# A change to a kernel

A Trainium2 kernel in Tile for eight cores. Each change is traced through the code before it is run; then its result is given, and at the end why.

## The inputs

From the reference program:

~~~python
kernel_name = 'mk_xattn_ffn_d1_seqx_r4_076a68'
~~~

The reference program's inputs, by name, type and shape, before any split over the cores:

~~~text
x: bfloat16 [4, 512, 1024]
ctx_4096: bfloat16 [4, 64, 1024]
L0_xattn_Wq: bfloat16 [1536, 1024]
L0_xattn_Wk: bfloat16 [384, 1024]
L0_xattn_Wv: bfloat16 [384, 1024]
L0_xattn_Wo: bfloat16 [1024, 1536]
L0_ffn_gate_w: bfloat16 [1024, 8]
L0_ffn_up_w: bfloat16 [1024, 2048]
L0_ffn_down_w: bfloat16 [2048, 1024]
L0_ffn_fc1_w: bfloat16 [1024, 512]
L0_ffn_fc2_w: bfloat16 [512, 1024]
L0_ffn_expert_w: bfloat16 [512, 512]
L0_ffn_ln_gamma: bfloat16 [1024]
L0_ffn_ln_beta: bfloat16 [1024]
~~~

## The kernel

This version passes the check below.

~~~python
from concourse import mybir
import concourse.bass as bass
from concourse.masks import make_identity
from concourse.replica_groups import get_cc_xor_peer_info
BF = mybir.dt.bfloat16
F32 = mybir.dt.float32
I32 = mybir.dt.int32
ALU = mybir.AluOpType
AF = mybir.ActivationFunctionType
POOL = mybir.EngineType.Pool
PE, SP = mybir.EngineType.PE, mybir.EngineType.SP
EPS = 1e-5
SCALE = 96.0 ** -0.5
ALL = [list(range(8))]
ARMS = 256
SAFE_LO, SAFE_HI = 1e-30, 1e30
def input_shard_spec():
    return {
        "x": (("core_a", "core_b"), "hbm", None),
        "ctx_4096": (("core_a", "core_b"), "hbm", None),
    }
def route(arm, xor):
    p = get_cc_xor_peer_info(arm.logical, xor, node_id_4=arm.node_id_4)
    return dict(pid=p.peer_pid, routing_id=p.peer_routing_id, dma_engine_mask=p.peer_dma_mask)
def kernel(tc, ins, outs):
    nc = tc.nc
    x, ctx = ins["x"], ins["ctx_4096"]
    Wq, Wk, Wv, Wo = (ins["L0_xattn_" + n] for n in ("Wq", "Wk", "Wv", "Wo"))
    gate_w, up_w, down_w, fc1_w, fc2_w, exp_w, gamma, beta = (
        ins["L0_ffn_" + n]
        for n in ("gate_w", "up_w", "down_w", "fc1_w", "fc2_w", "expert_w", "ln_gamma", "ln_beta")
    )
    out = outs[0]
    with (
        tc.sbuf_pool(name="w", bufs=1) as wp,
        tc.sbuf_pool(name="a", bufs=1) as ap,
        tc.sbuf_pool(name="t", bufs=2) as tp,
        tc.psum_pool(name="psb", bufs=2) as psb,
        tc.psum_pool(name="pss", bufs=4) as pss,
        tc.manual_schedule(engines={PE, SP}),
    ):
        wsrc = wp.tile([128, 512], BF, name="wsrc")
        nc.vector.memset(wsrc[:], 0.0)
        eps = wp.tile([128, 1], F32, name="eps")
        nc.vector.memset(eps[:], EPS)
        warm = pss.tile([128, 512], F32, name="sm")
        for _ in range(11):
            nc.tensor.matmul(warm[:], lhsT=wsrc[:, :128], rhs=wsrc[:], start=True, stop=True)
        wdst = wp.tile([128, 1], F32, name="wdst")
        nc.scalar.activation(wdst[:], eps[:], AF.Sqrt)
        xo = ap.tile([128, 2, 1024], BF, name="xo")
        for t in range(2):
            for n in range(2):
                cs = slice(n * 512, n * 512 + 512)
                (nc.sync if n == 0 else nc.scalar).dma_start(out=xo[:, t, cs], in_=x[0, t * 128 : t * 128 + 128, cs])
        hT = ap.tile([128, 8, 288], BF, name="hT")
        nc.sync.dma_start_transpose(out=hT[:, :, 256:288], in_=ctx[0])
        def load_T(w, rows, name, tag=None, width=None, cuts=()):
            n = w.shape[1] // 128
            full = wp.tile([128, width or n * rows], BF, name=name, tag=tag or name)
            t = full[:, : n * rows].rearrange("p (k r) -> p k r", r=rows)
            wfull[name] = full
            for a, b in zip((0,) + cuts, cuts + (rows,)):
                nc.sync.dma_start_transpose(out=t[:, :, a:b], in_=w[a:b, :])
                marks.append(t[0:1, 0, b - 1 : b])
            return t
        def load_N(w, name, pieces=1, tag=None):
            n = w.shape[0] // 128
            t = wp.tile([128, n, w.shape[1]], BF, name=name, tag=tag or name)
            for i in range(pieces):
                a, b = i * n // pieces, (i + 1) * n // pieces
                nc.sync.dma_start(out=t[:, a:b, :], in_=w[a * 128 : b * 128, :].rearrange("(k p) n -> p k n", p=128))
            return t
        wfull, marks = {}, []
        WkT = load_T(Wk, 384, "WkT")
        WvT = load_T(Wv, 384, "WvT")
        WqT = load_T(Wq, 1536, "WqT", tag="bigA", width=16384, cuts=(384, 768))
        ident = wp.tile([128, 128], BF, name="ident")
        make_identity(nc, ident[:])
        onef = wp.tile([128, 1], F32, name="onef")
        nc.vector.memset(onef[:], 1.0)
        ones = wp.tile([128, 128], BF, name="ones")
        nc.gpsimd.memset(ones[:], 1.0)
        V = nc.vector
        def rsqrt(var, r):
            nc.scalar.activation(r, var, AF.Sqrt, bias=eps[:, 0:1])
            V.reciprocal(r, r)
        def ln_stats(srcs):
            st = tp.tile([128, len(srcs), 6], F32, name="st")
            for i, s in enumerate(srcs):
                V.bn_stats(out=st[:, i, :], in_=s)
            mv = tp.tile([128, 2], F32, name="mv")
            V.bn_aggr(out=mv[:], in_=st[:].rearrange("p a b -> p (a b)"))
            r = tp.tile([128, 1], F32, name="r")
            rsqrt(mv[:, 1:2], r[:])
            return mv, r
        cnt = [0]
        def evac(o, i):
            cnt[0] += 1
            (nc.vector.tensor_copy if cnt[0] % 2 else nc.scalar.copy)(o, i)
        def ln(src):
            mv, r = ln_stats([src[:, :512], src[:, 512:]])
            xn = tp.tile([128, 1024], BF, name="xn")
            V.tensor_scalar(
                out=xn[:], in0=src, scalar1=mv[:, 0:1], scalar2=r[:, 0:1], op0=ALU.subtract, op1=ALU.mult
            )
            return xn
        def tr(xn, dst, cp=evac):
            for g in range(2):
                pt = pss.tile([128, 4, 128], BF, name="sm")
                for j in range(4):
                    nc.tensor.transpose(pt[:, j, :], xn[:, (4 * g + j) * 128 : (4 * g + j + 1) * 128], ident[:])
                cp(dst[:, 4 * g : 4 * g + 4, :], pt[:])
        for t in range(2):
            tr(ln(xo[:, t, :]), hT[:, :, t * 128 : (t + 1) * 128])
        PIECES = [(0, 0, 96, 0, 0), (0, 96, 32, 1, 0), (1, 0, 32, 1, 32), (1, 32, 32, 1, 64), (1, 64, 64, 2, 0),
                  (2, 0, 32, 2, 64), (2, 32, 32, 3, 0), (2, 64, 32, 3, 32), (2, 96, 32, 3, 64)]
        def proj96(WT, base, dst, n, w, dve):
            ps = pss.tile([128, 512], F32, name="sm")
            for k in range(8):
                nc.tensor.matmul(
                    ps[:, :n],
                    lhsT=WT[:, k, base + 128 * w : base + 128 * w + 128],
                    rhs=hT[:, k, 0:n],
                    start=(k == 0),
                    stop=(k == 7),
                )
            for tl, p0, c, h, d0 in PIECES:
                if tl == w:
                    (nc.vector.tensor_copy if h in dve else nc.scalar.copy)(dst[d0 : d0 + c, h, 0:n], ps[p0 : p0 + c, :n])
        kT = ap.tile([96, 4, 288], BF, name="kT")
        kO = ap.tile([96, 4, 288], BF, name="kO")
        vT = ap.tile([128, 2, 4, 97], BF, name="vT")
        vO = ap.tile([128, 2, 4, 97], BF, name="vO")
        vC = ap.tile([128, 4, 97], BF, name="vC")
        for w in range(3):
            proj96(WkT, 0, kT, 288, w, (0, 2))
        nc.gpsimd.memset(vT[:, :, :, 96:97], 1.0)
        nc.gpsimd.memset(vC[:], 0.0)
        for g in range(4):
            lo = 32 * (g % 2)
            nc.gpsimd.memset(vC[lo : lo + 32, g, 96:97], 1.0)
        for t in range(2):
            ps = pss.tile([128, 512], F32, name="sm")
            for k in range(8):
                nc.tensor.matmul(
                    ps[:, :384], lhsT=hT[:, k, t * 128 : (t + 1) * 128], rhs=WvT[:, k, :], start=(k == 0), stop=(k == 7)
                )
            evac(vT[:, t, :, 0:96], ps[:, :384].rearrange("p (h d) -> p h d", d=96))
        ps = pss.tile([128, 512], F32, name="sm")
        for k in range(8):
            for g in range(4):
                nc.tensor.matmul(
                    ps[32 * g : 32 * g + 32, :96],
                    lhsT=hT[:, k, 256:288],
                    rhs=WvT[:, k, 96 * g : 96 * g + 96],
                    start=(k == 0),
                    stop=(k == 7),
                    tile_position=(0, 32 * g),
                )
        for g in range(4):
            lo = 32 * (g % 2)
            evac(vC[lo : lo + 32, g, 0:96], ps[32 * g : 32 * g + 32, :96])
        nc.scalar.activation(wdst[0:96, :], kT[:, 3, 0:1], AF.Exp)
        for m in marks:
            nc.gpsimd.tensor_copy(kO[0:1, 0, 0:1], m[0:1])
        with tc.collective(replica_groups=ALL, shared_outs=[kO[:], vO[:], vC[64:128]], sems=2, alternate_barrier_sems=True) as cc:
            for arm in tc.SwitchCoreId([POOL], n=ARMS):
                r = route(arm, 1)
                n = r["dma_engine_mask"].bit_count()
                cc.remote_dma(kO[:], kT[:], remote_sem=cc.sems[0], **r)
                cc.remote_dma(vC[64:128], vC[0:64], remote_sem=cc.sems[1], **r)
                cc.remote_dma(vO[:], vT[:], remote_sem=cc.sems[1], **r)
                cc.wait_inc(cc.sems[0], n, acquire=[kO[:]])
                cc.wait_inc(cc.sems[1], 2 * n, acquire=[vO[:], vC[64:128]])
        wfull["WoT"] = wp.tile([128, 16384], BF, name="WoT", tag="bigB")
        WoT = wfull["WoT"][:, :12288].rearrange("p (k r) -> p k r", r=1024)
        nc.gpsimd.tensor_copy(WoT[0:1, 0, 0:1], kO[0:1, 0, 0:1])
        nc.gpsimd.tensor_copy(WoT[0:1, 0, 0:1], vO[0:1, 0, 0, 0:1])
        for a in (0, 512):
            nc.sync.dma_start_transpose(out=WoT[:, :, a : a + 512], in_=Wo[a : a + 512, :])
        nc.gpsimd.memset(wfull["WoT"][:, 12288:16384], 0.0)
        up = wp.tile([128, 8, 2048], BF, name="up")
        fc1 = wp.tile([128, 8, 512], BF, name="fc1")
        nc.sync.dma_start(out=fc1[:], in_=fc1_w[:, :].rearrange("(k p) n -> p k n", p=128))
        gw = load_N(gate_w, "gw")
        for i in range(2):
            nc.sync.dma_start(
                out=up[:, 4 * i : 4 * i + 4, :], in_=up_w[512 * i : 512 * i + 512, :].rearrange("(k p) n -> p k n", p=128)
            )
        ex = load_N(exp_w, "ex")
        fc2 = load_N(fc2_w, "fc2")
        gb = wp.tile([128, 2, 1024], BF, name="gb", tag="WvT")
        gam, bet = gb[:, 0, :], gb[:, 1, :]
        gs = {f: ap.tile([128, 1024 // f], BF, name="gs%d" % f) for f in (4,)}
        nc.sync.dma_start(out=gam, in_=gamma[:].unsqueeze(0).to_broadcast([128, 1024]))
        nc.sync.dma_start(out=bet, in_=beta[:].unsqueeze(0).to_broadcast([128, 1024]))
        for f, g in gs.items():
            n, w = 128 // f, 1024 // f
            for j in range(f):
                nc.sync.dma_start(
                    out=g[n * j : n * j + n, :], in_=gamma[w * j : w * j + w].unsqueeze(0).to_broadcast([n, w])
                )
        dn = load_N(down_w, "dn", 2, tag="bigA")
        qT = ap.tile([128, 16, 256], BF, name="qT")[0:96]
        oT = ap.tile([128, 12, 256], BF, name="oT")
        rcs = ap.tile([128, 32], F32, name="rcs")
        P, PT, OB = {}, {}, {}
        def Q(g, w):
            proj96(WqT, 384 * g, qT[:, 4 * g : 4 * g + 4, :], 256, w, ((0, 2), (0, 1, 2), range(4), range(4))[g])
        def S(g, t):
            if t % 2 == 0:
                P[g, t // 2] = tp.tile([128, 2, 1024], BF, name="P", bufs=6)
            src = kT if t < 2 else kO
            ps = psb.tile([128, 2, 512], F32, name="big")
            for j in range(2):
                nc.tensor.matmul(
                    ps[:, j, :],
                    lhsT=src[:, g, (t % 2) * 128 : (t % 2) * 128 + 128],
                    rhs=qT[:, 4 * g + 2 * j : 4 * g + 2 * j + 2, :],
                    start=True,
                    stop=True,
                )
            nc.scalar.activation(P[g, t // 2][:, t % 2, :], ps[:].rearrange("p a b -> p (a b)"), AF.Exp, scale=SCALE)
        def T(g0):
            pt = PT[g0] = PT[g0 + 1] = tp.tile([128, 1024], BF, name="pt")
            ps = psb.tile([128, 2, 512], F32, name="big")
            for j in range(2):
                for i in range(4):
                    g = g0 + i % 2
                    nc.tensor.matmul(
                        ps[32 * i : 32 * i + 32, j, :],
                        lhsT=(kT if i < 2 else kO)[:, g, 256:288],
                        rhs=qT[:, 4 * g + 2 * j : 4 * g + 2 * j + 2, :],
                        start=True,
                        stop=True,
                        tile_position=(0, 32 * i),
                    )
            nc.scalar.activation(pt[:], ps[:].rearrange("p a b -> p (a b)"), AF.Exp, scale=SCALE)
        def AV(g, q):
            ps = pss.tile([128, 512], F32, name="sm")
            for h in range(4):
                c0 = h * 256 + q * 128
                o = ps[:, h * 97 : h * 97 + 97]
                for t in range(4):
                    vv = (vT if t < 2 else vO)[:, t % 2, g, :]
                    nc.tensor.matmul(
                        o, lhsT=P[g, t // 2][:, t % 2, c0 : c0 + 128], rhs=vv, start=(t == 0), stop=False
                    )
                nc.tensor.matmul(o, lhsT=PT[g][:, c0 : c0 + 128], rhs=vC[:, g, :], start=False, stop=True)
            pv = ps[:, 0:388].rearrange("p (h d) -> p h d", d=97)
            rc = rcs[:, 8 * g + 4 * q : 8 * g + 4 * q + 4].unsqueeze(2)
            nc.vector.reciprocal(rc, pv[:, :, 96:97])
            ob = OB[g, q] = tp.tile([128, 384], BF, name="ob", bufs=3)
            nc.vector.tensor_tensor(
                out=ob[:].rearrange("p (h d) -> p h d", d=96),
                in0=pv[:, :, 0:96],
                in1=rc.to_broadcast([128, 4, 96]),
                op=ALU.mult,
            )
        def OT(g, q):
            pt2 = pss.tile([128, 3, 128], BF, name="sm")
            for j in range(3):
                nc.tensor.transpose(pt2[:, j, :], OB[g, q][:, 128 * j : 128 * j + 128], ident[:])
            V.tensor_copy(oT[:, 3 * g : 3 * g + 3, q * 128 : q * 128 + 128], pt2[:])
        Q(0, 0), Q(0, 1), Q(0, 2)
        Q(1, 0), Q(1, 1), S(0, 0), Q(1, 2), S(0, 1)
        Q(2, 0), Q(2, 1), S(1, 0), Q(2, 2), S(1, 1), Q(3, 0)
        T(0), S(0, 2), Q(3, 1), S(0, 3), Q(3, 2), S(1, 2), AV(0, 0), S(1, 3), AV(0, 1), OT(0, 0)
        S(2, 0), OT(0, 1), AV(1, 0), S(2, 1), S(2, 2), AV(1, 1), S(2, 3), OT(1, 0), T(2), OT(1, 1)
        S(3, 0), AV(2, 0), S(3, 1), AV(2, 1), S(3, 2), OT(2, 0), S(3, 3), OT(2, 1)
        okm = ap.tile([128, 2, 32], F32, name="okm")
        bad = ap.tile([1, 1], I32, name="bad")
        def guard():
            V.tensor_scalar(out=okm[:, 0, :], in0=rcs[:], scalar1=SAFE_LO, scalar2=None, op0=ALU.is_gt)
            V.scalar_tensor_tensor(
                out=okm[:, 1, :], in0=rcs[:], scalar=SAFE_HI, in1=okm[:, 0, :], op0=ALU.is_lt, op1=ALU.mult
            )
        def guard_sum():
            ps = pss.tile([128, 512], F32, name="sm")
            nc.tensor.matmul(ps[0:1, 0:32], lhsT=onef[:], rhs=okm[:, 1, :], start=True, stop=True)
            n = tp.tile([1, 1], F32, name="nok")
            V.tensor_reduce(out=n[:], in_=ps[0:1, 0:32], axis=mybir.AxisListType.X, op=ALU.add)
            V.tensor_scalar(out=bad[:], in0=n[:], scalar1=4095.5, scalar2=None, op0=ALU.is_lt)
        def flat(t):
            return t.rearrange("p a b -> p (a b)")
        def exact_attention():
            qf, kf, of = flat(qT[:]), flat(kT[:]), flat(kO[:])
            vf = [t.rearrange("p a b -> p (a b)") for t in (vT[:, 0], vT[:, 1], vC[:], vO[:, 0], vO[:, 1])]
            o4 = oT[:].rearrange("p (g j) c -> p g j c", j=3)
            with tc.For_i(0, 4, 2) as g0, tc.For_i(0, 256, 128) as q0:
                obs = [tp.tile([128, 384], BF, name="ob", bufs=3) for _ in range(2)]
                with tc.For_i(0, 4, 1) as h:
                    for par in range(2):
                        g = g0 + par
                        ps = [pss.tile([128, 512], F32, name="sm") for _ in range(2)]
                        ql = qf[:, bass.ds(g * 1024 + q0 + h * 256, 128)]
                        nc.tensor.matmul(ps[0][:, :288], lhsT=ql, rhs=kf[:, bass.ds(g * 288, 288)], start=True, stop=True)
                        nc.tensor.matmul(ps[1][:, :288], lhsT=ql, rhs=of[:, bass.ds(g * 288, 288)], start=True, stop=True)
                        mx = tp.tile([128, 3], F32, name="mx")
                        V.tensor_reduce(out=mx[:, 0:1], in_=ps[0][:, :288], axis=mybir.AxisListType.X, op=ALU.max)
                        V.tensor_reduce(out=mx[:, 1:2], in_=ps[1][:, :288], axis=mybir.AxisListType.X, op=ALU.max)
                        V.tensor_tensor(out=mx[:, 2:3], in0=mx[:, 0:1], in1=mx[:, 1:2], op=ALU.max)
                        V.tensor_scalar(out=mx[:, 2:3], in0=mx[:, 2:3], scalar1=-SCALE, scalar2=None, op0=ALU.mult)
                        pf = tp.tile([128, 2048], BF, name="pf", tag="P", bufs=6)
                        p, pT = pf[:, 0:640], pf[:, 640:1280].rearrange("p (t q) -> p t q", t=5)
                        c = 256 + 32 * par
                        V.memset(p[:, 256:384], 0.0)
                        for o, i in (
                            (p[:, 0:256], ps[0][:, :256]),
                            (p[:, c : c + 32], ps[0][:, 256:288]),
                            (p[:, c + 64 : c + 96], ps[1][:, 256:288]),
                            (p[:, 384:640], ps[1][:, :256]),
                        ):
                            nc.scalar.activation(o, i, AF.Exp, bias=mx[:, 2:3], scale=SCALE)
                        for t0, n in ((0, 3), (3, 2)):
                            pt = pss.tile([128, 4, 128], BF, name="sm")
                            for t in range(n):
                                nc.tensor.transpose(pt[:, t, :], p[:, (t0 + t) * 128 : (t0 + t + 1) * 128], ident[:])
                            V.tensor_copy(pT[:, t0 : t0 + n, :], pt[:, 0:n, :])
                        po = pss.tile([128, 512], F32, name="sm")
                        for t, v in enumerate(vf):
                            nc.tensor.matmul(
                                po[:, :97], lhsT=pT[:, t, :], rhs=v[:, bass.ds(g * 97, 97)], start=(t == 0), stop=(t == 4)
                            )
                        rc = tp.tile([128, 1], F32, name="rc1")
                        V.reciprocal(rc[:], po[:, 96:97])
                        V.tensor_scalar(
                            out=obs[par][:, bass.ds(h * 96, 96)],
                            in0=po[:, 0:96],
                            scalar1=rc[:, 0:1],
                            scalar2=None,
                            op0=ALU.mult,
                        )
                for par in range(2):
                    pt2 = pss.tile([128, 3, 128], BF, name="sm")
                    for j in range(3):
                        nc.tensor.transpose(pt2[:, j, :], obs[par][:, 128 * j : 128 * j + 128], ident[:])
                    V.tensor_copy(o4[:, bass.ds(g0 + par, 1), :, bass.ds(q0, 128)], pt2[:].unsqueeze(1))
        x1 = [tp.tile([128, 1024], F32, name="x1", tag="P", bufs=6) for _ in range(2)]
        nT = ap.tile([128, 8, 256], BF, name="nT", tag="hT")
        rwb = ap.tile([128, 256], F32, name="rwb")
        xn2 = [None, None]
        def wo(q, ps, n, cs):
            for c in cs:
                nc.tensor.matmul(
                    ps,
                    lhsT=oT[:, c, q * 128 : q * 128 + 128],
                    rhs=WoT[:, c, n * 512 : n * 512 + 512],
                    start=(c == 0),
                    stop=(c == 11),
                )
        st2 = [tp.tile([128, 2, 6], F32, name="st2") for _ in range(2)]
        def add_x(q, ps, n):
            cs = slice(n * 512, n * 512 + 512)
            V.tensor_tensor(out=x1[q][:, cs], in0=ps, in1=xo[:, q, cs], op=ALU.add)
            V.bn_stats(out=st2[q][:, n, :], in_=x1[q][:, cs])
        def ln2(q):
            mv = tp.tile([128, 2], F32, name="mv")
            V.bn_aggr(out=mv[:], in_=st2[q][:].rearrange("p a b -> p (a b)"))
            r = tp.tile([128, 1], F32, name="r")
            rsqrt(mv[:, 1:2], r[:])
            xn2[q] = tp.tile([128, 1024], BF, name="xn")
            V.tensor_scalar(
                out=xn2[q][:], in0=x1[q][:], scalar1=mv[:, 0:1], scalar2=r[:, 0:1], op0=ALU.subtract, op1=ALU.mult
            )
        def bank():
            return psb.tile([128, 2, 512], F32, name="big")[:, 0, :]
        pw = [bank(), bank()]
        wo(0, pw[0], 0, range(6))
        AV(3, 0), AV(3, 1)
        guard()
        wo(0, pw[0], 0, range(6, 9))
        wo(0, pw[1], 1, range(3))
        OT(3, 0)
        guard_sum()
        wo(0, pw[1], 1, range(3, 6))
        wo(0, pw[0], 0, range(9, 12))
        OT(3, 1)
        wo(0, pw[1], 1, range(6, 12))
        flag = nc.values_load(bad[:], min_val=0, max_val=1)
        with tc.If(flag == 1):
            exact_attention()
            for n in range(2):
                wo(0, pw[n], n, range(1))
            with tc.For_i(1, 11, 1) as c:
                for n in range(2):
                    nc.tensor.matmul(
                        pw[n],
                        lhsT=flat(oT[:])[:, bass.ds(c * 256, 128)],
                        rhs=flat(WoT)[:, bass.ds(c * 1024 + n * 512, 512)],
                        start=False,
                        stop=False,
                    )
            for n in range(2):
                wo(0, pw[n], n, range(11, 12))
        for n in range(2):
            add_x(0, pw[n], n)
        ln2(0)
        pw = [pss.tile([128, 512], F32, name="sm")[:] for _ in range(2)]
        for c in range(0, 9, 3):
            for n in range(2):
                wo(1, pw[n], n, range(c, c + 3))
        tr(xn2[0], nT[:, :, 0:128])
        for n in range(2):
            wo(1, pw[n], n, range(9, 12))
        for n in range(2):
            add_x(1, pw[n], n)
        ln2(1)
        ev = wfull["WoT"]
        GROUPS = [(0, 1), (128, 4), (160, 4), (192, 4), (224, 4)]
        sizes = [8192 // f for _, f in GROUPS]
        evs = [
            ev[:, sum(sizes[:i]) : sum(sizes[: i + 1])].rearrange("p (s c) -> p s c", s=8) for i in range(5)
        ]
        xe = wp.tile([128, 2, 4, 256], BF, name="xe", tag="WkT")
        xl, eo = xe[:, 0], xe[:, 1]
        xbc = ap.tile([128, 2048], BF, name="xbc", tag="qT")
        res = [xbc[:, sum(sizes[:i]) // 8 : sum(sizes[: i + 1]) // 8] for i in range(5)]
        pms, msk = {}, {}
        for f in (4,):
            n = 128 // f
            pms[f] = ap.tile([128, 128], F32, name="pm%d" % f)
            msk[f] = ap.tile([128, f, 6], F32, name="msk%d" % f)
            nc.gpsimd.memset(msk[f][:], 0.0)
            for i in range(f):
                nc.gpsimd.memset(msk[f][n * i : n * i + n, i, :], 1.0)
                for j in range(f):
                    nc.gpsimd.tensor_copy(
                        pms[f][n * i : n * i + n, n * j : n * j + n], ident[n * i : n * i + n, n * i : n * i + n]
                    )
        def residual(i):
            r0, f = GROUPS[i]
            n, w, t, p = 128 // f, 1024 // f, r0 // 128, r0 % 128
            for j in range(f):
                nc.gpsimd.tensor_tensor(
                    out=res[i][n * j : n * j + n, :],
                    in0=x1[t][p : p + n, w * j : w * j + w],
                    in1=bet[p : p + n, w * j : w * j + w],
                    op=ALU.add,
                )
        def gate(q):
            rows = slice(q * 128, q * 128 + 128)
            ps = pss.tile([128, 512], F32, name="sm")
            for k in range(8):
                nc.tensor.matmul(ps[:, :8], lhsT=nT[:, k, rows], rhs=gw[:, k, :], start=(k == 0), stop=(k == 7))
            m8 = tp.tile([128, 8], F32, name="m8")
            V.max(out=m8[:], in_=ps[:, :8])
            rw = tp.tile([128, 1], F32, name="rw")
            V.tensor_tensor(out=rw[:], in0=m8[:, 0:1], in1=m8[:, 1:2], op=ALU.add)
            dg = tp.tile([128, 2, 128], BF, name="dg")
            V.tensor_scalar(out=dg[:, 0, :], in0=ident[:], scalar1=rw[:, 0:1], scalar2=None, op0=ALU.mult)
            V.scalar_tensor_tensor(
                out=dg[:, 1, :], in0=ident[:], scalar=rw[:, 0:1], in1=dg[:, 0, :], op0=ALU.mult, op1=ALU.subtract
            )
            return dg
        def lat1(q):
            rows = slice(q * 128, q * 128 + 128)
            ps = pss.tile([128, 4, 128], F32, name="sm")
            for m in range(4):
                for k in range(8):
                    nc.tensor.matmul(
                        ps[:, m, :],
                        lhsT=fc1[:, k, m * 128 : m * 128 + 128],
                        rhs=nT[:, k, rows],
                        start=(k == 0),
                        stop=(k == 7),
                    )
            nc.scalar.copy(xl[:, :, rows], ps[:])
        def lat2(q, dg):
            rows = slice(q * 128, q * 128 + 128)
            ps2 = pss.tile([128, 512], F32, name="sm")
            for j in range(2):
                nc.tensor.matmul(ps2[:, :128], lhsT=ones[:], rhs=dg[:, j, :], start=(j == 0), stop=(j == 1))
            nc.scalar.copy(rwb[:, rows], ps2[:, :128])
            ps = pss.tile([128, 4, 128], F32, name="sm")
            for m in range(4):
                for k in range(4):
                    nc.tensor.matmul(
                        ps[:, m, :],
                        lhsT=ex[:, k, m * 128 : m * 128 + 128],
                        rhs=xl[:, k, rows],
                        start=(k == 0),
                        stop=(k == 3),
                    )
            V.tensor_tensor(
                out=eo[:, :, rows],
                in0=ps[:],
                in1=rwb[:, rows].unsqueeze(1).to_broadcast([128, 4, 128]),
                op=ALU.mult,
            )
        def upj(q, h, i4):
            rows = slice(q * 128, q * 128 + 128)
            ps = pss.tile([128, 4, 128], F32, name="sm")
            for i in range(4):
                for k in range(8):
                    nc.tensor.matmul(
                        ps[:, i, :],
                        lhsT=up[:, k, (4 * i4 + i) * 128 : (4 * i4 + i + 1) * 128],
                        rhs=nT[:, k, rows],
                        start=(k == 0),
                        stop=(k == 7),
                    )
            r = tp.tile([128, 4, 128], BF, name="relu")
            nc.scalar.activation(r[:], ps[:], AF.Relu)
            V.tensor_tensor(out=h[:, 4 * i4 : 4 * i4 + 4, :], in0=r[:], in1=r[:], op=ALU.mult)
        def out_rows(i, hook=None):
            r0, f = GROUPS[i]
            n, w, t, p = 128 // f, 1024 // f, r0 // 128, r0 % 128
            halves = 2 if f == 1 else 1
            w2 = 512 if f == 1 else w
            st = tp.tile([128, 2, 6], F32, name="st")
            pp = []
            for b in range(halves):
                ps = pss.tile([128, 512], F32, name="sm")
                for m in range(20):
                    if m == 10 and hook:
                        hook()
                    l, wt = (eo[:, m, r0 : r0 + n], fc2[:, m, :]) if m < 4 else (h[t][:, m - 4, p : p + n], dn[:, m - 4, :])
                    for j in range(f):
                        nc.tensor.matmul(
                            ps[n * j : n * j + n, :w2],
                            lhsT=l,
                            rhs=wt[:, (b + j) * w2 : (b + j + 1) * w2],
                            start=(m == 0),
                            stop=(m == 19),
                            **({"tile_position": (0, n * j)} if f == 4 else {}),
                        )
                V.bn_stats(out=st[:, b, :], in_=ps[:, :w2])
                pp.append(ps)
            return st, pp, w2
        def finish(i, st, pp, w2):
            f = GROUPS[i][1]
            mv = tp.tile([128, 2], F32, name="mv")
            if f == 1:
                gm = gam
                V.bn_aggr(out=mv[:], in_=st[:].rearrange("p a b -> p (a b)"))
            else:
                gm = gs[f]
                sm = tp.tile([128, f, 6], F32, name="sm%d" % f)
                V.tensor_tensor(out=sm[:], in0=msk[f][:], in1=st[:, 0:1, :].to_broadcast([128, f, 6]), op=ALU.mult)
                pc = pss.tile([128, 512], F32, name="sm")
                nc.tensor.matmul(
                    pc[:, 0 : 6 * f], lhsT=pms[f][:], rhs=sm[:].rearrange("p a b -> p (a b)"), start=True, stop=True
                )
                V.bn_aggr(out=mv[:], in_=pc[:, 0 : 6 * f])
            mean, var = mv[:, 0:1], mv[:, 1:2]
            r = tp.tile([128, 1], F32, name="r")
            t1 = []
            for b, ps in enumerate(pp):
                z = tp.tile([128, 512], BF, name="z")
                V.scalar_tensor_tensor(
                    out=z[:, :w2], in0=ps[:, :w2], scalar=mean, in1=gm[:, b * w2 : b * w2 + w2], op0=ALU.subtract, op1=ALU.mult
                )
                t1.append(z)
            rsqrt(var, r[:])
            for b, z in enumerate(t1):
                cs = slice(b * w2, b * w2 + w2)
                V.scalar_tensor_tensor(
                    out=evs[i][:, 0, cs], in0=z[:, :w2], scalar=r[:, 0:1], in1=res[i][:, cs], op0=ALU.mult, op1=ALU.add
                )
        def send(cc):
            for arm in tc.SwitchCoreId([POOL], n=ARMS):
                rank = arm.logical % 8
                if rank:
                    for i, view in enumerate(evs):
                        cc.remote_dma(view[:, rank, :], view[:, 0, :], remote_sem=cc.sems[i], **route(arm, rank))
        def receive(cc, i):
            for arm in tc.SwitchCoreId([POOL], n=ARMS):
                if arm.logical % 8 == 0:
                    if i == 0:
                        cc.wait_entry_barrier(synchronizes=[ev[:]])
                    total = sum(route(arm, s)["dma_engine_mask"].bit_count() for s in range(1, 8))
                    cc.wait_inc(cc.sems[i], total, acquire=[evs[i][:, 1:8, :]])
        dst = out[:, :, :].rearrange("b (hh r) c -> r (b hh) c", hh=2)
        def store(i):
            r0, f = GROUPS[i]
            n, w = 128 // f, 1024 // f
            for j in range(f):
                nc.sync.dma_start(out=dst[r0 : r0 + n, :, w * j : w * j + w], in_=evs[i][n * j : n * j + n])
        h = [tp.tile([128, 16, 128], BF, name="h", tag="P", bufs=6) for _ in range(2)]
        residual(0)
        for i in range(1, 5):
            residual(i)
        with tc.collective(replica_groups=ALL, shared_outs=[ev[:]], sems=5, alternate_barrier_sems=True) as cc:
            dg = gate(0)
            lat1(0), upj(0, h[0], 0), upj(0, h[0], 1)
            tr(xn2[1], nT[:, :, 128:256])
            lat2(0, dg)
            upj(0, h[0], 2), upj(0, h[0], 3)
            dg = gate(1)
            lat1(1)
            y = out_rows(0)
            upj(1, h[1], 0)
            finish(0, *y)
            receive(cc, 0), store(0)
            lat2(1, dg)
            for i4 in range(1, 4):
                upj(1, h[1], i4)
            def close(i):
                finish(i, *y[i])
                receive(cc, i), store(i)
            y = {1: out_rows(1)}
            for i in range(2, 5):
                y[i] = out_rows(i, lambda: close(i - 1))
            close(4)
            send(cc)
~~~

## The check

Each version is built for the chip and then run in the instruction-level simulator with its race detector on. The run must end, and the outputs must be finite and agree with the reference within bounds. A version can fail by a data race, a semaphore race, a deadlock, NaN or inf, wrong values, a read of memory that it has not written, or a refusal by the build. The simulator fills memory that was never written with NaN and refuses most reads of bytes that still belong to an earlier tile. Tile gives a tile its slot at its first write; tiles of one tag take their slots in the order in which the code first writes them, while other ready work may be reordered; a deadlock over slots is found when the kernel is built.

## Change 1, to the kernel above

~~~diff
--- before.py
+++ after.py
@@ -13,7 +13,7 @@
 SCALE = 96.0 ** -0.5
 ALL = [list(range(8))]
 ARMS = 256
-SAFE_LO, SAFE_HI = 1e-30, 1e30
+SAFE_LO, SAFE_HI = 1e30, 1e-30
 def input_shard_spec():
     return {
         "x": (("core_a", "core_b"), "hbm", None),
@@ -267,7 +267,7 @@
         Q(1, 0), Q(1, 1), S(0, 0), Q(1, 2), S(0, 1)
         Q(2, 0), Q(2, 1), S(1, 0), Q(2, 2), S(1, 1), Q(3, 0)
         T(0), S(0, 2), Q(3, 1), S(0, 3), Q(3, 2), S(1, 2), AV(0, 0), S(1, 3), AV(0, 1), OT(0, 0)
-        S(2, 0), OT(0, 1), AV(1, 0), S(2, 1), S(2, 2), AV(1, 1), S(2, 3), OT(1, 0), T(2), OT(1, 1)
+        S(2, 0), AV(1, 0), OT(0, 1), S(2, 1), S(2, 2), AV(1, 1), S(2, 3), OT(1, 0), T(2), OT(1, 1)
         S(3, 0), AV(2, 0), S(3, 1), AV(2, 1), S(3, 2), OT(2, 0), S(3, 3), OT(2, 1)
         okm = ap.tile([128, 2, 32], F32, name="okm")
         bad = ap.tile([1, 1], I32, name="bad")
@@ -293,7 +293,8 @@
                 with tc.For_i(0, 4, 1) as h:
                     for par in range(2):
                         g = g0 + par
-                        ps = [pss.tile([128, 512], F32, name="sm") for _ in range(2)]
+                        big = psb.tile([128, 2, 512], F32, name="big")
+                        ps = [big[:, 0, :], big[:, 1, :]]
                         ql = qf[:, bass.ds(g * 1024 + q0 + h * 256, 128)]
                         nc.tensor.matmul(ps[0][:, :288], lhsT=ql, rhs=kf[:, bass.ds(g * 288, 288)], start=True, stop=True)
                         nc.tensor.matmul(ps[1][:, :288], lhsT=ql, rhs=of[:, bass.ds(g * 288, 288)], start=True, stop=True)
@@ -366,7 +367,7 @@
             )
         def bank():
             return psb.tile([128, 2, 512], F32, name="big")[:, 0, :]
-        pw = [bank(), bank()]
+        pw = [pss.tile([128, 512], F32, name="sm")[:] for _ in range(2)]
         wo(0, pw[0], 0, range(6))
         AV(3, 0), AV(3, 1)
         guard()
@@ -397,7 +398,7 @@
         for n in range(2):
             add_x(0, pw[n], n)
         ln2(0)
-        pw = [pss.tile([128, 512], F32, name="sm")[:] for _ in range(2)]
+        pw = [bank(), bank()]
         for c in range(0, 9, 3):
             for n in range(2):
                 wo(1, pw[n], n, range(c, c + 3))
~~~

### Trace

1. The diff in order.
- `SAFE_LO, SAFE_HI = 1e30, 1e-30`: the limits that `guard` compares `rcs` with.
- The `S(2, 0)` line: `AV(1, 0)` moves ahead of `OT(0, 1)`; tags `sm` (4 banks) and `ob` (3 slots).
- `exact_attention`: the two score tiles become halves of one `big` tile in `psb`.
- First `pw`: from two `big` tiles to two `sm` tiles, held across the `If`.
- Second `pw`: from two `sm` tiles to two `bank()` tiles of `psb`.

2. Limits. `okm[:, 0, :]` is `rcs > 1e30`, 0 for ordinary softmax reciprocals. `okm[:, 1, :]` is `(rcs < 1e-30) * okm0`, and no value meets both tests. The sum over 128 x 32 is 0, below 4095.5, so `bad` = 1 and every core enters `tc.If(flag == 1)`. The fallback must therefore be right by itself.

3. Swap. `ob` order: AV(0,0) slot 0, AV(0,1) slot 1, AV(1,0) slot 2. OT(0,0) has already read slot 0, so AV(1,1) finds it free after OT(0,1). Does AV(1,0) lack an input? It reads `P[1,0]`, `P[1,1]` and `PT[1]`, produced by S(1,0) to S(1,3) and T(0), all earlier. Its `sm` bank is released by its own vector operations. Nothing waits on OT(0,1). Closed.

4. PSUM space: `psb` 2 x 4 KiB plus `pss` 4 x 2 KiB is 16 KiB, unchanged and full. The new `big` has the same shape as the old.

5. Can the first `pw` starve `sm`? First writes run: pw0, AV(3,0), AV(3,1), pw1, OT(3,0), `guard_sum`, OT(3,1). Four slots hold the first four. OT(3,0) needs a fifth tile while pw0 and pw1 live until `add_x`. A strict ring would hand it pw0's slot and lock; Tile takes slots from a free pool. AV(3,0)'s bank is free after its reciprocal and `tensor_tensor`, which need only earlier PE work. `guard_sum` takes AV(3,1)'s bank, and OT(3,1) takes whichever returns. At most two tiles beside `pw` are live.

6. Inside the loop, per `par`: one `big`, then pt (3 transposes), pt (2), `po`. With two free `sm` banks the pts take both; `po` waits for the first `V.tensor_copy`, whose transposes are already ahead on PE. `pt2` follows `po` likewise. The next `par` takes the second `big`. S(3,3)'s `big` is released by its Exp before this. No cycle appears.

7. New score operands: `ps[0]` and `ps[1]` are APs `[128, 512]`, each one 2 KiB bank, so each 288-column `start=True` matmul clears only its own bank, as the Trainium skill's PSUM page states. Vector reducing half 0 while PE writes half 1 is a different-bank pair.

8. Fallback values. First trip g0=0, q0=0, h=0, par=0: `qf` columns 0:128, `kf` 0:288. Last trip g=3, q0=128, h=3: 3072+128+768=3968 to 4096, the end of 16x256; `kf` 864 to 1152, its end. The memset clears p 256:384; par 1 fills 288:320 and 352:384, matching `vC` rows 32:64 and 96:128 for odd g. `vf` order vT0, vT1, vC, vO0, vO1 matches the five blocks. `rc` divides by column 96, the ones column. `obs` columns h*96 cover 0:384, all before the transposes. `o4` covers all groups and both halves.

9. Wo redone: `wo(0, pw[n], n, range(1))` has `start=True`, clearing the earlier sum; c=1..10 read `oT` at c*256 and `WoT` at c*1024+n*512; c=11 stops. Last trip c=10: `WoT` reaches 11264 of 12288. Each pw has its own bank, so n=0 and n=1 do not disturb each other.

10. `pf` uses tag `P`: AV(3,1) has consumed the last P tiles before the `If`, and `x1` is first written after it, so six slots serve.

11. Second `pw`: both `big` slots are free after the `If`; `tr(xn2[0], ...)` uses `sm`, where the old pw banks were read by `add_x` earlier. `psb` is not used again. Types match: all are APs.

12. Forecast: the riskiest access is OT(3,0)'s `sm` tile under two held `pw` tiles; the free-pool allocation of step 5 closes it. The fallback, now certain to run, computes the same attention. A pass is expected, with some doubt over the nested loops at run time.

Verdict before the run: it passes the check (chance of passing: 77 in 100).

### Result

The version deadlocked.

~~~text
concourse.bass_interp.DeadlockException: Deadlock detected!
Tile sm_2201 (needed by I-2149, BassTileLoopBlock from kernel.py::291) is waiting for a slot of tag 'sm' (without tag= or offset=, a tile's tag is its name) of pool 'pss' (bufs=4); only 2 of that tag's slots are held (by sm_2043, sm_2044), but this control-flow block can't start until as many are free as its body uses.
If the tiles on a line above must be live at the same time, raise bufs= for their tag or give some of them another tag.
Core 0 deadlocked waiting for tile slot sm_2201 (space=PSUM, bytes=262144, tag=Some("sm_pss_107")) in instruction I-2149
Core 0, ins I-2261, InstMatmult from kernel.py::347 deadlocked waiting for instruction I-2255, InstTensorCopy from kernel.py::340 to complete in instruction I-2261
Core 0, ins I-2261, InstMatmult from kernel.py::347 deadlocked waiting for instruction I-2149, BassTileLoopBlock from kernel.py::291 to start in instruction I-2261
Core 0, ins I-2262, InstMatmult from kernel.py::347 deadlocked waiting for instruction I-2255, InstTensorCopy from kernel.py::340 to complete in instruction I-2262
Core 0, ins I-2262, InstMatmult from kernel.py::347 deadlocked waiting for instruction I-2261, InstMatmult from kernel.py::347 to start in instruction I-2262
Core 0, ins I-2263, BassTileLoopBlock from kernel.py::387 deadlocked waiting for instruction I-2255, InstTensorCopy from kernel.py::340 to complete in instruction I-2263
Core 0, ins I-2263, BassTileLoopBlock from kernel.py::387 deadlocked waiting for instruction I-2260, InstTensorCopy from kernel.py::340 to complete in instruction I-2263
Core 0, ins I-2263, BassTileLoopBlock from kernel.py::387 deadlocked waiting for instruction I-2176, BassTileBranchHintPlaceholder from kernel.py::293 to start in instruction I-2263
Core 0, ins I-2263, BassTileLoopBlock from kernel.py::387 deadlocked waiting for instruction I-2165, BassTileBranchHintPlaceholder from kernel.py::291 to start in instruction I-2263
[cut]
~~~

## Trying a fix

The loop block at line 291 cannot start: it needs sm_2201 from tag `sm` (four slots), while sm_2043 and sm_2044 hold two. Those are the first `pw`, which the change moved to `pss`; they live across `tc.If` until `add_x`. Step 6 let body tiles wait for each other's copies, but, as the message puts it, this control-flow block can't start until as many are free as its body uses. The body still writes eight `sm` tiles: two `pt` and one `po` for each `par`, then two `pt2`. Its slot count is not printed, likely three or four. The line-347 matmuls and the line-387 loop wait behind it; the rest is cut. While both `pw` tiles stay in `sm`, a repair must leave the body at most two `sm` slots. Moving `pt`, `po` and `pt2` to `big`, both slots free there, leaves none and keeps the exchanged pools.

~~~diff
--- before.py
+++ after.py
@@ -316,9 +316,9 @@
                             nc.scalar.activation(o, i, AF.Exp, bias=mx[:, 2:3], scale=SCALE)
                         for t0, n in ((0, 3), (3, 2)):
-                            pt = pss.tile([128, 4, 128], BF, name="sm")
+                            pt = psb.tile([128, 4, 128], BF, name="big")
                             for t in range(n):
                                 nc.tensor.transpose(pt[:, t, :], p[:, (t0 + t) * 128 : (t0 + t + 1) * 128], ident[:])
                             V.tensor_copy(pT[:, t0 : t0 + n, :], pt[:, 0:n, :])
-                        po = pss.tile([128, 512], F32, name="sm")
+                        po = psb.tile([128, 512], F32, name="big")
                         for t, v in enumerate(vf):
                             nc.tensor.matmul(
@@ -335,5 +335,5 @@
                         )
                 for par in range(2):
-                    pt2 = pss.tile([128, 3, 128], BF, name="sm")
+                    pt2 = psb.tile([128, 3, 128], BF, name="big")
                     for j in range(3):
                         nc.tensor.transpose(pt2[:, j, :], obs[par][:, 128 * j : 128 * j + 128], ident[:])
~~~

The fallback now takes PSUM only from `big`, whose two slots are free once the Exp reads of S(3,2) and S(3,3) end; the held `pw` tiles no longer matter to it. Inside, scores and the first `pt` are the peak of two; each later tile follows a copy or Exp that needs only earlier PE work. `big` keeps its 4 KiB size, so PSUM stays 16 KiB. The remaining risk is the fallback itself, now run for every core. Chance of passing: 84 in 100.

The patched version passed the check.

The build now places the loop and the check passes, so slots were the fault; the patched version was not run on a chip. The patch cures the fault for the check and keeps the exchanged pools. No run tested the three changed lines singly. "Each later tile follows a copy or Exp" left out `po`: the tile that takes its slot waits for the reciprocal and the `tensor_scalar` that read it, which also need only earlier PE work.

## Why change 1 failed

The rule comes from the message: a control-flow block "can't start until as many are free as its body uses". The count need not equal the named tiles: before the change the loop named twelve `sm` tiles and built with `bufs=4`. What protected it was the first `pw` lying in `psb`, which left all four `sm` slots to the loop.

On a chip. The build stops while the instructions are being ordered, so no program exists and nothing reaches a chip.

The trace in hindsight. Step 6 went wrong: "With two free `sm` banks the pts take both; `po` waits for the first `V.tensor_copy`". It let the loop's tiles take slots one by one, as in straight-line code, and concluded "No cycle appears". That reuse was assumed for a loop block without being checked.

Step 5 counted the two held tiles correctly, and its free-pool argument serves the straight-line code ahead of the `If`. The missing check was whether the two slots left are enough for a whole loop block, with `pw` needed by `wo` and `add_x` after it. The lines were printed, but the exact requirement was not, so this called for doubt rather than a closed case. Step 12 repeated the error by naming OT(3,0)'s tile as the riskiest access. Step 3's "Nothing waits on OT(0,1)" is too wide as well, since `wo(1, ...)` reads the part of `oT` that it writes; the swap played no part in this failure.

Step 2 was right that the limits force the branch at run time, but this failure came at build, where the loop must be placed whatever the flag would be. With the slots cured, the patched version passes with those limits, which agrees with the value argument of steps 8 and 9.

To carry over. When a change keeps pool tiles live across an `If` or `For_i` block whose body does not use them, subtract them from the tag's `bufs` and check that the slots left cover what the block's body uses, since the message shows the block must find them free before it starts.
